# Software-pipelining of the layer-norm and gate phase on VectorE and ScalarE, plus two reorderings in the delta-rule step (TensorE tail, value convolution)

A Trainium2 kernel in raw Bass, reviewed for correctness before it was run.

## The reference

~~~python
import numpy as np
import jax
import jax.numpy as jnp
def _softmax(x, axis=-1):
    return jax.nn.softmax(x, axis=axis)
def _gelu(x):
    return jax.nn.gelu(x, approximate=True)
def _silu(x):
    return jax.nn.silu(x)
def _sigmoid(x):
    return jax.nn.sigmoid(x)
def _layernorm(x, axis=-1, eps=1e-05):
    m = jnp.mean(x, axis=axis, keepdims=True)
    v = jnp.var(x, axis=axis, keepdims=True)
    return (x - m) / jnp.sqrt(v + eps)
def _scatter_add(tgt, idx, src, axis=0):
    return tgt.at[idx].add(src)
def _segment_sum(src, seg, n):
    return jax.ops.segment_sum(src, seg, n)
kernel_name = 'mk_seq_preln_d1_jaxref_r4_15a2a5'
def setup_inputs(seed: int=0):
    np.random.seed(seed)
    _w = jnp.asarray
    def _L0_attn_setup():
        import jax, jax.numpy as jnp
        import numpy as np
        H, DK, DV, GG = (16, 128, 128, 16)
        NG = DK // GG
        SCALE = DK ** (-0.5)
        EPS = 1e-05
        def _short_conv(x, w):
            K = w.shape[1]
            xp = jnp.pad(x, ((0, 0), (K - 1, 0), (0, 0)))
            y = jax.lax.conv_general_dilated(xp, jnp.transpose(w)[:, None, :], (1,), 'VALID', dimension_numbers=('NWC', 'WIO', 'NWC'), feature_group_count=w.shape[0])
            return jax.nn.silu(y)
        def _l2norm(x, eps=1e-06):
            return x * jax.lax.rsqrt(jnp.sum(x * x, -1, keepdims=True) + eps)
        def _forward(hidden_states, Wq, Wk, Wv, conv_q, conv_k, conv_v, Wf1, Wf2, Wb, A_log, dt_bias, Wg, bg, norm_w, Wo):
            B, T, D = hidden_states.shape
            q = _short_conv(hidden_states @ Wq, conv_q).reshape(B, T, H, DK)
            k = _short_conv(hidden_states @ Wk, conv_k).reshape(B, T, H, DK)
            v = _short_conv(hidden_states @ Wv, conv_v).reshape(B, T, H, DV)
            q = _l2norm(q) * SCALE
            k = _l2norm(k)
            g_grouped = (hidden_states @ Wf1 @ Wf2).reshape(B, T, H, NG)
            g_eff = -jnp.exp(A_log)[:, None] * jax.nn.softplus(g_grouped + dt_bias.reshape(H, NG))
            g_eff = jnp.repeat(g_eff, GG, axis=-1)
            beta = jax.nn.sigmoid(hidden_states @ Wb)
            def step(S, inp):
                qt, kt, vt, gt, bt = inp
                S = S * jnp.exp(gt)[..., None]
                err = jnp.einsum('bhk,bhkv->bhv', kt, S)
                delta = bt[..., None] * (vt - err)
                S = S + kt[..., None] * delta[:, :, None, :]
                ot = jnp.einsum('bhk,bhkv->bhv', qt, S)
                return (S, ot)
            tm = lambda x: jnp.moveaxis(x, 1, 0)
            S0 = jnp.zeros((B, H, DK, DV), hidden_states.dtype)
            _, o = jax.lax.scan(step, S0, (tm(q), tm(k), tm(v), tm(g_eff), tm(beta)))
            o = jnp.moveaxis(o, 0, 1)
            gate = (hidden_states @ Wg + bg).reshape(B, T, H, DV)
            y = o * jax.nn.silu(gate)
            y = y * jax.lax.rsqrt(jnp.mean(y * y, -1, keepdims=True) + EPS) * norm_w
            return y.reshape(B, T, H * DV) @ Wo
        key = jax.random.key(seed)
        ks = jax.random.split(key, 16)
        B, T, D = (2, 256, 512)
        KD, VD = (H * DK, H * DV)
        init = lambda k, sh: jax.random.normal(k, sh, jnp.float32) * 0.02
        return {'hidden_states': jax.random.normal(ks[0], (B, T, D), jnp.float32), 'Wq': init(ks[1], (D, KD)), 'Wk': init(ks[2], (D, KD)), 'Wv': init(ks[3], (D, VD)), 'conv_q': init(ks[4], (KD, 4)), 'conv_k': init(ks[5], (KD, 4)), 'conv_v': init(ks[6], (VD, 4)), 'Wf1': init(ks[7], (D, DV)), 'Wf2': init(ks[8], (DV, H * NG)), 'Wb': init(ks[9], (D, H)), 'A_log': jnp.log(jax.random.uniform(ks[10], (H,), jnp.float32, 1.0, 16.0)), 'dt_bias': jnp.zeros((H * NG,), jnp.float32), 'Wg': init(ks[11], (D, VD)), 'bg': jnp.zeros((VD,), jnp.float32), 'norm_w': jnp.ones((DV,), jnp.float32), 'Wo': init(ks[12], (VD, D))}
    _L0_attn_in = _L0_attn_setup()
    def _L0_ffn_setup():
        import jax, jax.numpy as jnp
        import numpy as np
        D_MODEL = 512
        D_FF = 352
        N_EXPERTS = 6
        TOP_K = 2
        B, S = (8, 1024)
        key = jax.random.key(seed)
        ks = jax.random.split(key, 6)
        x = jax.random.normal(ks[0], (B, S, D_MODEL), dtype=jnp.float32)
        W1 = jax.random.normal(ks[1], (N_EXPERTS, D_MODEL, D_FF), dtype=jnp.float32) * 0.02
        b1 = jax.random.normal(ks[2], (N_EXPERTS, D_FF), dtype=jnp.float32) * 0.02
        W2 = jax.random.normal(ks[3], (N_EXPERTS, D_FF, D_MODEL), dtype=jnp.float32) * 0.02
        b2 = jax.random.normal(ks[4], (N_EXPERTS, D_MODEL), dtype=jnp.float32) * 0.02
        gate_W = jax.random.normal(ks[5], (N_EXPERTS, D_MODEL), dtype=jnp.float32) * 0.02
        return {'x': x, 'gate_W': gate_W, 'W1': W1, 'b1': b1, 'W2': W2, 'b2': b2}
    _L0_ffn_in = _L0_ffn_setup()
    _d = {'L0_attn_hidden_states': _L0_attn_in['hidden_states'], 'L0_attn_Wq': _L0_attn_in['Wq'], 'L0_attn_Wk': _L0_attn_in['Wk'], 'L0_attn_Wv': _L0_attn_in['Wv'], 'L0_attn_conv_q': _L0_attn_in['conv_q'], 'L0_attn_conv_k': _L0_attn_in['conv_k'], 'L0_attn_conv_v': _L0_attn_in['conv_v'], 'L0_attn_Wf1': _L0_attn_in['Wf1'], 'L0_attn_Wf2': _L0_attn_in['Wf2'], 'L0_attn_Wb': _L0_attn_in['Wb'], 'L0_attn_A_log': _L0_attn_in['A_log'], 'L0_attn_dt_bias': _L0_attn_in['dt_bias'], 'L0_attn_Wg': _L0_attn_in['Wg'], 'L0_attn_bg': _L0_attn_in['bg'], 'L0_attn_norm_w': _L0_attn_in['norm_w'], 'L0_attn_Wo': _L0_attn_in['Wo'], 'L0_ffn_gate_W': _L0_ffn_in['gate_W'], 'L0_ffn_W1': _L0_ffn_in['W1'], 'L0_ffn_b1': _L0_ffn_in['b1'], 'L0_ffn_W2': _L0_ffn_in['W2'], 'L0_ffn_b2': _L0_ffn_in['b2']}
    _x0 = _d['L0_attn_hidden_states']
    _d['L0_attn_hidden_states'] = jax.random.normal(jax.random.fold_in(jax.random.key(seed), 1), (4, 1024, 512), dtype=_x0.dtype)
    del _x0
    return _d
def reference(L0_attn_hidden_states, L0_attn_Wq, L0_attn_Wk, L0_attn_Wv, L0_attn_conv_q, L0_attn_conv_k, L0_attn_conv_v, L0_attn_Wf1, L0_attn_Wf2, L0_attn_Wb, L0_attn_A_log, L0_attn_dt_bias, L0_attn_Wg, L0_attn_bg, L0_attn_norm_w, L0_attn_Wo, L0_ffn_gate_W, L0_ffn_W1, L0_ffn_b1, L0_ffn_W2, L0_ffn_b2):
    def _L0_attn_ref(hidden_states, Wq, Wk, Wv, conv_q, conv_k, conv_v, Wf1, Wf2, Wb, A_log, dt_bias, Wg, bg, norm_w, Wo):
        import jax, jax.numpy as jnp
        import numpy as np
        H, DK, DV, GG = (16, 128, 128, 16)
        NG = DK // GG
        SCALE = DK ** (-0.5)
        EPS = 1e-05
        def _short_conv(x, w):
            K = w.shape[1]
            xp = jnp.pad(x, ((0, 0), (K - 1, 0), (0, 0)))
            y = jax.lax.conv_general_dilated(xp, jnp.transpose(w)[:, None, :], (1,), 'VALID', dimension_numbers=('NWC', 'WIO', 'NWC'), feature_group_count=w.shape[0])
            return jax.nn.silu(y)
        def _l2norm(x, eps=1e-06):
            return x * jax.lax.rsqrt(jnp.sum(x * x, -1, keepdims=True) + eps)
        def _forward(hidden_states, Wq, Wk, Wv, conv_q, conv_k, conv_v, Wf1, Wf2, Wb, A_log, dt_bias, Wg, bg, norm_w, Wo):
            B, T, D = hidden_states.shape
            q = _short_conv(hidden_states @ Wq, conv_q).reshape(B, T, H, DK)
            k = _short_conv(hidden_states @ Wk, conv_k).reshape(B, T, H, DK)
            v = _short_conv(hidden_states @ Wv, conv_v).reshape(B, T, H, DV)
            q = _l2norm(q) * SCALE
            k = _l2norm(k)
            g_grouped = (hidden_states @ Wf1 @ Wf2).reshape(B, T, H, NG)
            g_eff = -jnp.exp(A_log)[:, None] * jax.nn.softplus(g_grouped + dt_bias.reshape(H, NG))
            g_eff = jnp.repeat(g_eff, GG, axis=-1)
            beta = jax.nn.sigmoid(hidden_states @ Wb)
            def step(S, inp):
                qt, kt, vt, gt, bt = inp
                S = S * jnp.exp(gt)[..., None]
                err = jnp.einsum('bhk,bhkv->bhv', kt, S)
                delta = bt[..., None] * (vt - err)
                S = S + kt[..., None] * delta[:, :, None, :]
                ot = jnp.einsum('bhk,bhkv->bhv', qt, S)
                return (S, ot)
            tm = lambda x: jnp.moveaxis(x, 1, 0)
            S0 = jnp.zeros((B, H, DK, DV), hidden_states.dtype)
            _, o = jax.lax.scan(step, S0, (tm(q), tm(k), tm(v), tm(g_eff), tm(beta)))
            o = jnp.moveaxis(o, 0, 1)
            gate = (hidden_states @ Wg + bg).reshape(B, T, H, DV)
            y = o * jax.nn.silu(gate)
            y = y * jax.lax.rsqrt(jnp.mean(y * y, -1, keepdims=True) + EPS) * norm_w
            return y.reshape(B, T, H * DV) @ Wo
        return _forward(hidden_states, Wq, Wk, Wv, conv_q, conv_k, conv_v, Wf1, Wf2, Wb, A_log, dt_bias, Wg, bg, norm_w, Wo)
    def _L0_ffn_ref(x, gate_W, W1, b1, W2, b2):
        import jax, jax.numpy as jnp
        import numpy as np
        D_MODEL = 512
        D_FF = 352
        N_EXPERTS = 6
        TOP_K = 2
        B, S = (8, 1024)
        gate_logits = jnp.einsum('bd,ed->be', x.mean(axis=1), gate_W)
        gate_probs = jax.nn.softmax(gate_logits, axis=-1)
        topk_vals, topk_idx = jax.lax.top_k(gate_probs, TOP_K)
        topk_vals = topk_vals / topk_vals.sum(axis=-1, keepdims=True)
        W1g = W1[topk_idx]
        b1g = b1[topk_idx]
        W2g = W2[topk_idx]
        b2g = b2[topk_idx]
        h = jnp.einsum('bsd,bkdf->bksf', x, W1g) + b1g[:, :, None, :]
        h = jax.nn.gelu(h, approximate=False)
        eo = jnp.einsum('bksf,bkfd->bksd', h, W2g) + b2g[:, :, None, :]
        return jnp.einsum('bk,bksd->bsd', topk_vals, eo)
    x = L0_attn_hidden_states
    x = x + _L0_attn_ref(_layernorm(x, axis=-1), L0_attn_Wq, L0_attn_Wk, L0_attn_Wv, L0_attn_conv_q, L0_attn_conv_k, L0_attn_conv_v, L0_attn_Wf1, L0_attn_Wf2, L0_attn_Wb, L0_attn_A_log, L0_attn_dt_bias, L0_attn_Wg, L0_attn_bg, L0_attn_norm_w, L0_attn_Wo)
    x = x + _L0_ffn_ref(_layernorm(x, axis=-1), L0_ffn_gate_W, L0_ffn_W1, L0_ffn_b1, L0_ffn_W2, L0_ffn_b2)
    return x
_drawn_inputs = setup_inputs
def setup_inputs(seed=0):
    import zlib
    import numpy as np
    out = dict(_drawn_inputs(seed))
    spreads = {'L0_attn_dt_bias': (0.0, 0.8), 'L0_attn_bg': (0.0, 0.8), 'L0_attn_norm_w': (1.0, 0.6)}
    factors = {'L0_attn_Wq': 8.0,
     'L0_attn_Wk': 8.0,
     'L0_attn_Wv': 8.0,
     'L0_attn_conv_q': 8.0,
     'L0_attn_conv_k': 8.0,
     'L0_attn_conv_v': 8.0,
     'L0_attn_Wf1': 8.0,
     'L0_attn_Wf2': 8.0,
     'L0_attn_Wb': 8.0,
     'L0_attn_A_log': 8.0,
     'L0_attn_Wg': 8.0,
     'L0_attn_Wo': 8.0,
     'L0_ffn_b1': 64.0,
     'L0_ffn_b2': 28.308,
     'L0_ffn_gate_W': 4.872,
     'L0_ffn_W1': 6.223,
     'L0_ffn_W2': 5.695}
    for name, (base, spread) in spreads.items():
        noise = np.random.default_rng([zlib.crc32(name.encode()), seed]).standard_normal(out[name].shape)
        drawn = base * np.exp(spread * noise) if base else spread * noise
        out[name] = jnp.asarray(drawn.astype(out[name].dtype))
    for name, factor in factors.items():
        out[name] = (out[name] * factor).astype(out[name].dtype)
    return out
~~~

## The kernel before

This version passed the check below.

Parts that the change does not touch are left out, as marked.

~~~python
from contextlib import ExitStack
import concourse.bass as bass
from concourse import mybir
P = 128
F32 = mybir.dt.float32
F32R = mybir.dt.float32r
I32 = mybir.dt.int32
U32 = mybir.dt.uint32
ALU = mybir.AluOpType
ACT = mybir.ActivationFunctionType
AX_X = mybir.AxisListType.X
class Step:
    def __init__(self, par_a=None, a=None, ja=None, a_first=False, par_m=None, m=None, jm=None, m_first=False,
                 par_b=None, b=None, h=None, j=None, ends=False):
        self.par_a, self.a, self.ja, self.a_first = par_a, a, ja, a_first
        self.par_m, self.m, self.jm, self.m_first = par_m, m, jm, m_first
        self.par_b, self.b, self.h, self.j, self.ends = par_b, b, h, j, ends
class Signal:
    def __init__(self, sem, per):
        self.sem, self.per = sem, per
    def at(self, unit, k):
        return unit * self.per + k
# ... lines 23 to 25 left out
def preln_delta_moe(nc, x, Wq, Wk, Wv, conv_q, conv_k, conv_v, Wf1, Wf2, Wb, A_log, dt_bias, Wg, bg,
                    norm_w, Wo, gate_W, W1, b1, W2, b2, out):
    B, T, D = x.shape
    H = A_log.shape[0]
    HC = Wq.shape[1]
    NG = Wf2.shape[1] // H
    GG = P // NG
    KC = D // P
    J = T // P
    UC = B * P
    TAPS = conv_q.shape[1]
    HALO = TAPS - 1
    LEVELS = 7
    SCALE = float(P) ** -0.5
    L2_EPS, LN_EPS = 1e-6, 1e-5
    E, _, FF = W1.shape
    FCH = [(0, 128), (128, 128), (256, FF - 256)]
    NF = len(FCH)
    assert HC == H * P and UC == 512 and H * NG == P and H % 2 == 0 and J % 2 == 0 and J > 2 and 256 < FF <= 384
    TINY, GRAIN = 2.0 ** -80, 2.0 ** 46
    assert 1 << LEVELS == P
    y_scratch = nc.dram_tensor("y_scratch", [J, B, P, H, P], F32, kind="Internal").ap()
    beta_scratch = nc.dram_tensor("beta_scratch", [H, J, UC], F32, kind="Internal").ap()
    decay_scratch = nc.dram_tensor("decay_scratch", [H, NG, J, UC], F32, kind="Internal").ap()
    with ExitStack() as whole:
        bank = [whole.enter_context(nc.psum_tensor(f"bank{i}", [P, 512], F32)) for i in range(8)]
        ident = whole.enter_context(nc.sbuf_tensor("ident", [P, P], F32))
        ones = whole.enter_context(nc.sbuf_tensor("ones", [P, P], F32))
        ln_eps = whole.enter_context(nc.sbuf_tensor("ln_eps", [P, 1], F32))
# ... lines 55 to 58 left out
def attention(nc, ctx, env):
# ... lines 60 to 67 left out
    def sb(name, shape, dt=F32):
        return ctx.enter_context(nc.sbuf_tensor(name, shape, dt))
    def sem(name):
        return ctx.enter_context(nc.semaphore(name))
# ... lines 72 to 81 left out
    ZI = sb("ZI", [P, LEVELS - 1, UC], F32R)
    norm_w_col = sb("norm_w_col", [P, 1])
    l2_eps = sb("l2_eps", [P, 1])
    with ExitStack() as c0:
        def sb0(name, shape, dt=F32):
            return c0.enter_context(nc.sbuf_tensor(name, shape, dt))
        def sem0(name):
            return c0.enter_context(nc.semaphore(name))
# ... lines 90 to 94 left out
        rate_col = sb0("rate_col", [P, 1])
        xt = [sb0(f"xt{p}", [P, B, D]) for p in range(2)]
        stats = sb0("stats", [P, B, 6])
        mv = sb0("mv", [P, B, 2])
        log_var = sb0("log_var", [P, B])
        rstd = sb0("rstd", [P, B])
        f1_sb = sb0("f1_sb", [P, UC])
        b_exp = sb0("b_exp", [H, UC])
        b_den = sb0("b_den", [H, UC])
        b_out = sb0("b_out", [H, UC])
        z = sb0("z", [P, UC])
        z_abs = sb0("z_abs", [P, UC])
        z_exp = sb0("z_exp", [P, UC])
        z_s = sb0("z_s", [P, UC])
        z_s2 = sb0("z_s2", [P, UC])
        z_sum = sb0("z_sum", [P, UC])
        softplus = sb0("softplus", [P, UC])
        decay = sb0("decay", [P, UC])
        consts_loaded = sem0("consts_loaded")
        x_loaded = [sem0(f"x_loaded{p}") for p in range(2)]
        pool_steps = sem0("pool_steps")
        ln_steps = sem0("ln_steps")
        xn_ready = sem0("xn_ready")
        x_transposed = sem0("x_transposed")
        xT_ready = sem0("xT_ready")
        beta_logits_done = sem0("beta_logits_done")
        beta_exp_ready = sem0("beta_exp_ready")
        beta_steps = sem0("beta_steps")
        f1_done = sem0("f1_done")
        f1_ready = sem0("f1_ready")
        f2_done = sem0("f2_done")
        sp_act_steps = sem0("sp_act_steps")
        sp_vec_steps = sem0("sp_vec_steps")
        softplus_ready = sem0("softplus_ready")
        rate_steps = sem0("rate_steps")
        z_exp_ready = sem0("z_exp_ready")
        waits_passed0 = sem0("waits_passed0")
        decay_ready = sem0("decay_ready")
        scratch_stored = sem0("scratch_stored")
        NCONST = 5 + NG
        ATANH = [2.0 / n for n in range(1, 16, 2)]
        SP_STEPS = 4 + len(ATANH)
        block = c0.enter_context(nc.Block())
        @block.sync
        def _(sp):
            x_chunks = x.rearrange("b (j t) d -> j t b d", t=P)
            for p in range(2):
                sp.dma_start(xt[p][:], x_chunks[p]).then_inc(x_loaded[p], 16)
            sp.dma_start(wf1[:], Wf1.rearrange("(k p) f -> p k f", p=P)).then_inc(consts_loaded, 16)
            sp.dma_start(wf2[:], Wf2).then_inc(consts_loaded, 16)
# ... lines 145 to 147 left out
            for g in range(NG):
                sp.dma_start(alog_col[g::NG, :], A_log.rearrange("(c o) -> c o", o=1)).then_inc(consts_loaded, 16)
            sp.sem_inc(scratch_stored, 32)
            def store(j):
                sp.wait_ge(beta_steps, j * 2 + 2)
                sp.dma_start(beta_scratch[:, bass.ds(j, 1), :].rearrange("h a c -> h (a c)"),
                             b_out[:]).then_inc(scratch_stored, 16)
                sp.wait_ge(decay_ready, j + 1)
                sp.dma_start(decay_scratch.rearrange("h g j c -> (h g) j c")[:, bass.ds(j, 1), :]
                             .rearrange("h a c -> h (a c)"), decay[:]).then_inc(scratch_stored, 16)
            with sp.Fori(0, J // 2 - 1) as jj:
                for p in range(2):
                    j = sp.snap(jj * 2 + p)
                    sp.wait_ge(x_transposed, j * KC + KC)
                    sp.dma_start(xt[p][:], x_chunks[bass.ds(j + 2, 1)].rearrange("a t b d -> (a t) b d")) \
                        .then_inc(x_loaded[p], 16)
                    store(j)
            for j in range(J - 2, J):
                store(j)
            sp.wait_ge(scratch_stored, 32 * (J + 1))
        @block.gpsimd
        def _(pool):
# ... lines 170 to 179 left out
            nc.gpsimd.memset(state[:], 0.0)
            pool.wait_ge(pool_steps, 3)
            nc.gpsimd.tensor_copy(ident_r[:], ident[:])
            each = ident[:].unsqueeze(1).to_broadcast([P, B, P])
            nc.gpsimd.tensor_copy(ident_each[:].rearrange("p (b t) -> p b t", b=B), each)
            nc.gpsimd.tensor_scalar(all_pairs[:, 0].rearrange("p (b t) -> p b t", b=B), each, -1.0, None, ALU.mult)
            for l in range(LEVELS - 1):
                nc.gpsimd.tensor_copy(ZI[:, l].rearrange("p (b t) -> p b t", b=B), each)
            for l in range(LEVELS):
                nc.gpsimd.tensor_scalar(pairs[:, l].rearrange("p (b t) -> p b t", b=B), each, 0.0, None, ALU.mult)
            for l in range(LEVELS):
                half, blocks = 1 << l, P >> (l + 1)
                m = level_mask[:, l, :].rearrange("p (b m s) -> p b m s", b=B, m=blocks)
                nc.gpsimd.affine_select(out=m, in_=m, compare_op=ALU.is_ge, fill=0.0, base=0,
                                        pattern=[[0, B], [-2 * half, blocks], [0, half]],
                                        channel_multiplier=1).then_inc(pool_steps, 1)
                pool.wait_ge(pool_steps, 4 + 2 * l)
                nc.gpsimd.affine_select(out=m, in_=m, compare_op=ALU.is_ge, fill=0.0, base=half - 1,
                                        pattern=[[0, B], [2 * half, blocks], [0, half]],
                                        channel_multiplier=-1).then_inc(pool_steps, 1)
        @block.vector
        def _(dve):
            dve.wait_ge(rate_steps, 1)
            nc.vector.tensor_scalar(rate_col[:], alog_col[:], -1.0, None, ALU.mult).then_inc(rate_steps, 1)
            with dve.Fori(0, J // 2) as jj:
                for p in range(2):
                    j = dve.snap(jj * 2 + p)
                    dve.wait_ge(x_loaded[p], jj * 16 + 16)
                    for b in range(B):
                        last = nc.vector.bn_stats(stats[:, b, :], xt[p][:, b, :])
                    last.then_inc(ln_steps, 1)
                    wait_apart(dve, ln_steps, j * 4 + 1, waits_passed0)
                    for b in range(B):
                        last = nc.vector.bn_aggr(mv[:, b, :], stats[:, b, :])
                    last.then_inc(ln_steps, 1)
                    dve.wait_ge(ln_steps, j * 4 + 4)
                    for b in range(B):
                        last = nc.vector.tensor_scalar(xt[p][:, b, :], xt[p][:, b, :], mv[:, b, 0:1], rstd[:, b:b + 1],
                                                       ALU.subtract, ALU.mult)
                    last.then_inc(xn_ready, 1)
                    dve.wait_ge(beta_exp_ready, j + 1)
                    nc.vector.tensor_scalar(b_den[:], b_exp[:], 1.0, None, ALU.add).then_inc(beta_steps, 1)
                    dve.wait_ge(beta_steps, j * 2 + 1)
                    dve.wait_ge(scratch_stored, j * 32 + 32)
                    nc.vector.reciprocal(b_out[:], b_den[:]).then_inc(beta_steps, 1)
                    n = j * SP_STEPS
                    def chained(k, ins):
                        ins.then_inc(sp_vec_steps, 1)
                        dve.wait_ge(sp_vec_steps, n + k)
                    dve.wait_ge(z_exp_ready, j + 1)
                    chained(1, nc.vector.tensor_scalar(z_s[:], z_exp[:], 2.0, None, ALU.add))
                    chained(2, nc.vector.reciprocal(z_s[:], z_s[:]))
                    chained(3, nc.vector.tensor_tensor(z_s[:], z_s[:], z_exp[:], ALU.mult))
                    chained(4, nc.vector.tensor_tensor(z_s2[:], z_s[:], z_s[:], ALU.mult))
                    chained(5, nc.vector.tensor_scalar(z_sum[:], z_s2[:], ATANH[-1], None, ALU.mult))
                    for k, c in enumerate(ATANH[-2:0:-1]):
                        chained(6 + k, nc.vector.scalar_tensor_tensor(z_sum[:], z_sum[:], c, z_s2[:], ALU.add, ALU.mult))
                    chained(SP_STEPS, nc.vector.scalar_tensor_tensor(z_sum[:], z_sum[:], ATANH[0], z_s[:], ALU.add, ALU.mult))
                    nc.vector.scalar_tensor_tensor(softplus[:], z[:], 0.0, z_sum[:], ALU.max,
                                                   ALU.add).then_inc(softplus_ready, 1)
        @block.scalar
        def _(act):
            nc.scalar.preload_act_table_set("natural_log_exp_and_others")
            act.wait_ge(consts_loaded, 16 * NCONST)
            nc.scalar.activation(alog_col[:], alog_col[:], ACT.Exp).then_inc(rate_steps, 1)
            act.wait_ge(rate_steps, 2)
            act.wait_ge(pool_steps, 3)
            with act.Fori(0, J) as j:
                act.wait_ge(ln_steps, j * 4 + 2)
                nc.scalar.activation(log_var[:], mv[:, :, 1], ACT.Ln, bias=ln_eps[:, 0:1]).then_inc(ln_steps, 1)
                act.wait_ge(ln_steps, j * 4 + 3)
                nc.scalar.activation(rstd[:], log_var[:], ACT.Exp, scale=-0.5).then_inc(ln_steps, 1)
                for k in range(KC):
                    act.wait_ge(x_transposed, j * KC + (k + 1))
                    nc.scalar.activation(xT[:, k, bass.ds(j * UC, UC)], bank[k][:], ACT.Copy).then_inc(xT_ready, 1)
                act.wait_ge(beta_logits_done, j + 1)
                nc.scalar.activation(b_exp[:], bank[5][0:H, :], ACT.Exp, scale=-1.0).then_inc(beta_exp_ready, 1)
                act.wait_ge(f1_done, j + 1)
                nc.scalar.activation(f1_sb[:], bank[4][:], ACT.Copy).then_inc(f1_ready, 1)
                act.wait_ge(f2_done, j + 1)
                nc.scalar.activation(z[:], bank[6][:], ACT.Identity, bias=dt_col[:, 0:1]).then_inc(sp_act_steps, 1)
                act.wait_ge(sp_act_steps, j * 2 + 1)
                nc.scalar.activation(z_abs[:], z[:], ACT.Abs).then_inc(sp_act_steps, 1)
                act.wait_ge(sp_act_steps, j * 2 + 2)
                nc.scalar.activation(z_exp[:], z_abs[:], ACT.Exp, scale=-1.0).then_inc(z_exp_ready, 1)
                act.wait_ge(softplus_ready, j + 1)
                act.wait_ge(scratch_stored, j * 32 + 32)
                nc.scalar.activation(decay[:], softplus[:], ACT.Exp, scale=rate_col[:, 0:1]).then_inc(decay_ready, 1)
        @block.tensor
        def _(pe):
            pe.wait_ge(pool_steps, 2)
            pe.wait_ge(consts_loaded, 16 * NCONST)
            with pe.Fori(0, J // 2) as jj:
                for p in range(2):
                    j = pe.snap(jj * 2 + p)
                    pe.wait_ge(xn_ready, j + 1)
                    for k in range(KC):
                        for b in range(B):
                            last = nc.tensor.transpose(bank[k][:, b * P:(b + 1) * P], xt[p][:, b, k * P:(k + 1) * P],
                                                       ident[:])
                        last.then_inc(x_transposed, 1)
                    pe.wait_ge(xT_ready, j * KC + KC)
                    for k in range(KC):
                        last = nc.tensor.matmul(bank[5][0:H, :], wb[:, k, :], xT[:, k, bass.ds(j * UC, UC)],
                                                start=k == 0, stop=k == KC - 1)
                    last.then_inc(beta_logits_done, 1)
                    for k in range(KC):
                        last = nc.tensor.matmul(bank[4][:], wf1[:, k, :], xT[:, k, bass.ds(j * UC, UC)],
                                                start=k == 0, stop=k == KC - 1)
                    last.then_inc(f1_done, 1)
                    pe.wait_ge(f1_ready, j + 1)
                    nc.tensor.matmul(bank[6][:], wf2[:], f1_sb[:], start=True, stop=True).then_inc(f2_done, 1)
    weights = [sb(f"weights{p}", [P, 4, KC, P]) for p in range(2)]
    taps = [sb(f"taps{p}", [P, 3, TAPS]) for p in range(2)]
    bg_col = [sb(f"bg_col{p}", [P, 1]) for p in range(2)]
    pre = sb("pre", [P, 3, B, HALO + P])
# ... lines 296 to 305 left out
    KQ = sb("KQ", [P, 2, UC])
    KQ_scan = sb("KQ_scan", [P, 2, UC])
    KR = sb("KR", [P, UC])
    total = [decay_u] + [sb(f"total{l}", [P, UC >> l]) for l in range(1, LEVELS + 1)]
    X = sb("X", [P, UC], F32R)
# ... lines 311 to 322 left out
    HEAD_LOADS = 8
    REFINEMENTS = 2
# ... lines 325 to 346 left out
    qk_halo_ready, v_halo_ready = signal("qk_halo_ready", 1), signal("v_halo_ready", 1)
    qk_conv_steps, v_conv_steps = signal("qk_conv_steps", 2 * TAPS), signal("v_conv_steps", TAPS)
    state_ready = signal("state_ready", 1)
    chunk_decay_ready = signal("chunk_decay_ready", 1)
# ... lines 351 to 394 left out
    def walk(eng, step):
        step(Step(par_a=0, a=0, ja=0, a_first=True))
        step(Step(par_a=0, a=1, ja=1, par_m=0, m=0, jm=0, m_first=True))
        def head(h, par, last):
            with eng.Fori(0, J - 2) as j:
                b = eng.snap(h * J + j)
                step(Step(par_a=par, a=b + 2, ja=j + 2, par_m=par, m=b + 1, jm=j + 1, par_b=par, b=b, h=h, j=j))
# ... lines 402 to 418 left out
    def _(sp):
# ... lines 420 to 444 left out
        def load_next(h, par):
            wait(sp, gate_ready, h * J - 1, 1)
            wait(sp, v_conv_steps, h * J - 1, TAPS)
            load_head(h + 1, 1 - par)
        sp.wait_ge(head_loaded, 16 * HEAD_LOADS)
# ... lines 450 to 458 left out
    def _(pe):
        def step(s):
# ... lines 461 to 516 left out
            def inverse_z(l):
# ... lines 518 to 523 left out
                for i in range(B):
                    last = nc.tensor.matmul(bank[5][:, half_cols(i)], pairs[:, l, cols(i)], halves(T_inv[:, cols(i)], l, 0),
                                            start=True, stop=True)
                last.then_inc(z_done.sem, 1)
            def inverse_xt(l):
# ... lines 529 to 535 left out
                if l < LEVELS - 1:
                    for i in range(B):
                        last = nc.tensor.matmul(bank[7][:, half_cols(i)], X[:, cols(i)], halves(ZI[:, l - 1, cols(i)], l, 0),
                                                start=True, stop=True)
                    last.then_inc(t_done.sem, 1)
                for i in range(B):
                    last = nc.tensor.matmul(bank[6][:, half_cols(i)], ZI[:, l - 1, cols(i)], halves(X[:, cols(i)], l, 1),
                                            start=True, stop=True)
                last.then_inc(x_done.sem, 1)
            def sums(which):
# ... lines 546 to 550 left out
                elif m is not None:
                    wait(pe, sums_taken, m, 2)
                    if b is not None:
                        pe.wait_ge(y_sums_free, b + 1)
                nc.tensor.matmul(bank[2][:], ones[:], squares[:, which, :], start=True, stop=True).then_inc(sums_done.sem, 1)
            def apply_inverse(to):
                for i in range(B):
                    last = nc.tensor.matmul(bank[5][:, cols(i)], X[:, cols(i)], to[:, cols(i)], start=True, stop=True)
                return last
            def refine(n):
# ... lines 561 to 568 left out
                for i in range(B):
                    last = nc.tensor.matmul(bank[7][:, cols(i)], pairs_scan[:, 0, cols(i)], delta[:, cols(i)], start=True,
                                            stop=True)
                last.then_inc(product_done.sem, 1)
            def correct_by_residual(n):
# ... lines 574 to 604 left out
            if b is not None:
                wait(pe, v_silu_ready, b, 1)
                wait(pe, scan_ready, b, 1)
                for i in range(B):
                    nc.tensor.matmul(bank[7][:, cols(i)], v_u[:, cols(i)], ident[:], start=True, stop=False)
                    last = nc.tensor.matmul(bank[7][:, cols(i)], KQ_scan[:, 0, cols(i)], state[:, cols(i)], start=False,
                                            stop=True)
                last.then_inc(u_done.sem, 1)
            level(5)
            inverse_xt(6)
            project(3, (0,))
            if b is not None:
                wait(pe, x_ready, b, LEVELS - 1)
                for i in range(B):
                    last = nc.tensor.matmul(bank[6][:, cols(i)], state[:, cols(i)], KQ_scan[:, 1, cols(i)], start=i == 0,
                                            stop=False, skip_group_check=True)
                last.then_inc(o_state_done.sem, 1)
            if b is not None:
                wait(pe, u_ready, b, 1)
                apply_inverse(U_r).then_inc(delta_done.sem, 1)
            project(3, (1,))
            refine(0)
            level(6)
            correct_by_residual(0)
            project(3, (2,))
            refine(1)
            sums(1)
            correct_by_residual(1)
            project(3, (3,))
            if b is not None:
                wait(pe, delta_refined, b, REFINEMENTS)
                for i in range(B):
                    last = nc.tensor.matmul(bank[6][:, cols(i)], delta[:, cols(i)], pairs_scan[:, 1, cols(i)], start=False,
                                            stop=i == B - 1, skip_group_check=True)
                last.then_inc(o_done.sem, 1)
                for i in range(B):
                    last = nc.tensor.matmul(bank[7][:, cols(i)], k_rows[:, cols(i)], delta[:, cols(i)], start=True, stop=True)
                last.then_inc(s_done.sem, 1)
            if m is not None:
                wait(pe, keys_scaled, m, LEVELS)
                wait(pe, pairs_ready, m, LEVELS)
                for i in range(B):
                    last = nc.tensor.transpose(bank[4][:, cols(i)], KR[:, cols(i)], ident[:])
                last.then_inc(k_transposed.sem, 1)
            transpose_pairs()
            if b is not None:
                if a is not None:
                    wait(pe, sums_taken, a, 2)
                wait(pe, y_sq_ready, b, 1)
                nc.tensor.matmul(bank[2][:], mean_ones[:], y_sq[:], start=True, stop=True).then_inc(y_sums_done.sem, 1)
        walk(pe, step)
    @block.vector
    def _(dve):
        dve.sem_inc(state_ready.sem, 1)
        def step(s):
            a, m, b = s.a, s.m, s.b
            def halo(u, first, before, steps, per, rows, ready):
                if u is None:
                    return
                if before is not None:
                    wait(dve, steps, before, per)
                if first:
                    nc.vector.memset(pre[:, rows, :, 0:HALO], 0.0).then_inc(ready.sem, 1)
                else:
                    nc.vector.tensor_copy(pre[:, rows, :, 0:HALO], pre[:, rows, :, P:P + HALO]).then_inc(ready.sem, 1)
            def convolve(w, which=range(TAPS)):
                u, before, par = (a, m, s.par_a) if w < 2 else (m, b, s.par_m)
                if u is None:
                    return
                steps, n = (qk_conv_steps, w * TAPS) if w < 2 else (v_conv_steps, 0)
                if 0 in which:
                    if w < 2:
                        wait(dve, qk_pre_ready, u, w + 1)
                    else:
                        wait(dve, v_pre_ready, u, 1)
# ... lines 680 to 686 left out
                for t in which:
# ... lines 688 to 690 left out
                    nc.vector.scalar_tensor_tensor(conv[:, w], pre[:, w, :, t:t + P], taps[par][:, w, t:t + 1], conv[:, w],
                                                   ALU.mult, ALU.add).then_inc(steps.sem, 1)
            def scale(l):
                if m is None:
# ... lines 695 to 730 left out
            def first_inverse():
                if m is None:
                    return
                wait(dve, t_done, m, 1)
                nc.vector.tensor_tensor(T_inv[:], bank[7][:], ident_each[:], ALU.add).then_inc(t1_ready.sem, 1)
            def add_identity_to_z(l):
                if b is None:
                    return
                wait(dve, z_done, b, l)
                nc.vector.tensor_tensor(halves(ZI[:, l - 1], l, 0),
                                        bank[5][:, 0:UC // 2].rearrange("p (m s) -> p m s", s=1 << l),
                                        halves(ident_each[:], l, 0), ALU.add).then_inc(zi_ready.sem, 1)
            def take_residual(n):
                if b is None:
                    return
                wait(dve, product_done, b, n + 1)
                if n == 0:
                    wait(dve, u_kept, b, 1)
                nc.vector.tensor_tensor(residual[:], bank[7][:], U_sb[:], ALU.add).then_inc(residual_ready.sem, 1)
            def correct_delta(n):
                if b is None:
                    return
                wait(dve, correction_done, b, n + 1)
                if n >= 1:
                    wait(dve, delta_refined, b, n)
                nc.vector.tensor_tensor(delta[:], delta[:], bank[5][:], ALU.add).then_inc(delta_refined.sem, 1)
            def unit_inputs():
                if a is None:
                    return
                wait(dve, rnorm_ready, a, 2)
                wait(dve, unit_loaded, a, 32)
                nc.vector.tensor_tensor(k_hat[:], silu[:, 1], rnorm[:, 1], ALU.mult)
                nc.vector.scalar_tensor_tensor(q_hat[:], silu[:, 0], SCALE, rnorm[:, 0], ALU.mult,
                                               ALU.mult).then_inc(hats_ready.sem, 1)
                wait(dve, hats_ready, a, 1)
                if m is not None:
                    wait(dve, k_transposed, m, 1)
                nc.vector.tensor_tensor(KR[:], k_hat[:], beta_u[:], ALU.mult)
                if m is not None:
                    wait(dve, scan_ready, m, 1)
                nc.vector.scalar_tensor_tensor(KQ[:, 0], k_hat[:], -1.0, decay_u[:], ALU.mult, ALU.mult)
                nc.vector.tensor_tensor(KQ[:, 1], q_hat[:], decay_u[:], ALU.mult).then_inc(unit_ready.sem, 1)
            halo(a, s.a_first, m, qk_conv_steps, 2 * TAPS, slice(0, 2), qk_halo_ready)
            halo(m, s.m_first, b, v_conv_steps, TAPS, slice(2, 3), v_halo_ready)
            add_identity_to_z(1)
            keep_diagonal()
            scale(0)
            keep_pairs(0)
            for l in range(1, LEVELS - 1):
                add_identity_to_z(l + 1)
                scale(l)
                keep_pairs(l)
                if l >= 2:
                    convolve(l // 2 - 1, range(l % 2 * 2, l % 2 * 2 + 2))
            convolve(2)
            take_residual(0)
            scale(LEVELS - 1)
            correct_delta(0)
            keep_pairs(LEVELS - 1)
            take_residual(1)
            correct_delta(1)
            if b is not None:
                wait(dve, o_done, b, 1)
                wait(dve, gate_ready, b, 1)
                nc.vector.tensor_tensor(yg[:], bank[6][:], gate[:], ALU.mult).then_inc(yg_ready.sem, 1)
                wait(dve, s_done, b, 1)
                if s.ends:
                    nc.vector.memset(state[:], 0.0).then_inc(state_ready.sem, 1)
                else:
                    wait(dve, chunk_decay_ready, b, 1)
                    for i in range(B):
                        last = nc.vector.scalar_tensor_tensor(state[:, cols(i)], state[:, cols(i)], chunk_decay[:, i:i + 1],
                                                              bank[7][:, cols(i)], ALU.mult, ALU.add)
                    last.then_inc(state_ready.sem, 1)
            if m is not None:
                wait(dve, scaled, m, LEVELS)
                if b is not None:
                    dve.wait_ge(state_ready.sem, b + 2)
                nc.vector.tensor_copy(chunk_decay[:], total[LEVELS][:]).then_inc(chunk_decay_ready.sem, 1)
            unit_inputs()
            first_inverse()
            if b is not None:
                wait(dve, y_rn_ready, b, 1)
                dve.wait_ge(y_stored, b * 16 + 16)
                nc.vector.scalar_tensor_tensor(y_out[:], yg[:], norm_w_col[:, 0:1], y_rn[:], ALU.mult,
                                               ALU.mult).then_inc(y_ready.sem, 1)
        walk(dve, step)
    @block.scalar
    def _(act):
        act.sem_inc(y_stored, 16)
        act.sem_inc(y_sums_free, 1)
        def step(s):
# ... lines 823 to 834 left out
            def silu_squares(w):
                if a is None:
                    return
                wait(act, qk_conv_steps, a, (w + 1) * TAPS)
                if w == 0 and m is not None:
                    wait(act, unit_ready, m, 1)
# ... lines 841 to 844 left out
            def silu_v():
                if b is None:
                    return
                wait(act, v_conv_steps, b, TAPS)
                nc.scalar.activation(v_u[:], conv[:, 2].rearrange("p b t -> p (b t)"),
                                     ACT.Silu).then_inc(v_silu_ready.sem, 1)
# ... lines 851 to 932 left out
    def _(pool):
# ... lines 934 to 944 left out
        def step(s):
# ... lines 946 to 949 left out
            wait_apart(pool, t_done.sem, t_done.at(s.m, 1), pool_waits_passed)
            nc.gpsimd.tensor_tensor(X[:], pairs[:, 0], ident_each[:], ALU.add).then_inc(x1_ready.sem, 1)
        walk(pool, step)
def mixture(nc, ctx, env):
# ... lines 954 to 957 left out
    TOP = 2
    HALF_T = T // 2
    HALVES = T // 512
    GROUPS = HALVES * TOP * NF
    LAST = FCH[-1][1]
    def sb(name, shape, dt=F32):
        return ctx.enter_context(nc.sbuf_tensor(name, shape, dt))
    def sem(name):
        return ctx.enter_context(nc.semaphore(name))
# ... lines 967 to 1025 left out
    EXPERT_LOADS = 16 * TOP * 6
    ROUTE_STEPS = 7
    block = ctx.enter_context(nc.Block())
    @block.sync
    def _(sp):
        sp.dma_start(wo[:], Wo.rearrange("(h v) d -> v h d", v=P)).then_inc(consts_loaded, 16)
        for k in range(KC):
            sp.dma_start(gate_w[:, k, :], gate_W.rearrange("e (k p) -> p k e", p=P)[:, k, :],
                         allow_slow_non_contiguous=True).then_inc(consts_loaded, 16)
        with sp.Fori(0, B) as b:
            for j in range(J):
# ... lines 1037 to 1042 left out
            for n in range(TOP):
# ... lines 1044 to 1046 left out
                sp.dma_start(b1_col[:, n, 0:2], b1[at, 0:256].rearrange("a (c p) -> p (a c)", p=P),
                             allow_slow_non_contiguous=True).then_inc(experts_loaded, 16)
                sp.dma_start(b1_col[0:LAST, n, 2:3], b1[at, 256:FF].rearrange("a p -> p a"),
                             allow_slow_non_contiguous=True).then_inc(experts_loaded, 16)
                sp.dma_start(w2[:, n, 0:2], W2[at, 0:256, :].rearrange("a (c p) d -> p (a c) d", p=P)).then_inc(experts_loaded, 16)
                sp.dma_start(w2[0:LAST, n, 2], W2[at, 256:FF, :].rearrange("a p d -> (a p) d")).then_inc(experts_loaded, 16)
                sp.dma_start(b2_row[:, n], b2[at, :]).then_inc(experts_loaded, 16)
    @block.tensor
    def _(pe):
        def transpose_tile(b, j):
            pe.wait_ge(xn_ready, b * J + (j + 1))
            if j >= 2:
                pe.wait_ge(xnT_ready, b * J + (j - 1))
# ... lines 1060 to 1063 left out
        with pe.Fori(0, B) as b:
# ... lines 1065 to 1076 left out
            pe.wait_ge(share_ready, b + 1)
            nc.tensor.matmul(bank[3][:, 0:TOP], ones[0:1, :], share[:], start=True, stop=True).then_inc(share_spread, 1)
            pe.wait_ge(experts_loaded, b * EXPERT_LOADS + EXPERT_LOADS)
            g = 0
# ... lines 1081 to 1103 left out
    def _(dve):
# ... lines 1105 to 1107 left out
        with dve.Fori(0, B) as b:
            for j in range(J):
# ... lines 1110 to 1112 left out
                dve.wait_ge(tile_loaded[p], b * (16 * J) + 32 * (j // 2 + 1))
                nc.vector.tensor_tensor(x1[:, j], bank[p][:], x_in[p][:], ALU.add).then_inc(x1_ready, 1)
                dve.wait_ge(x1_ready, b * J + (j + 3))
                nc.vector.bn_stats(stats[:], x1[:, j]).then_inc(ln_steps, 1)
                wait_apart(dve, ln_steps, b * (4 * J) + (4 * j + 1), dve_waits_passed)
                nc.vector.bn_aggr(mv[:], stats[:]).then_inc(ln_steps, 1)
                dve.wait_ge(ln_steps, b * (4 * J) + (4 * j + 4))
                if j >= 2:
                    dve.wait_ge(xn_transposed, b * J + (j - 1))
                nc.vector.tensor_scalar(xn[p][:], x1[:, j], mv[:, 0:1], rstd[:], ALU.subtract, ALU.mult).then_inc(xn_ready, 1)
            dve.wait_ge(xnT_ready, b * J + J)
            nc.vector.tensor_reduce(token_sum[:], xnT[:], AX_X, ALU.add).then_inc(token_sum_ready, 1)
            R = ROUTE_STEPS
            steps = [0]
            def chained(ins):
                ins.then_inc(route_steps, 1)
                steps[0] += 1
                wait_apart(dve, route_steps, b * R + steps[0], dve_waits_passed)
# ... lines 1131 to 1151 left out
            nc.vector.scalar_tensor_tensor(b2_mix[:], b2_row[:, 1], share[:, 1:2], b2_part[:], ALU.mult,
                                           ALU.add).then_inc(w2_ready, 1)
            for j in range(J):
                dve.wait_ge(ffn_done, b * J + (j + 1))
                dve.wait_ge(out_stored[j % 2], b * (8 * J) + 16 * (j // 2 + 1))
                nc.vector.tensor_tensor(o_out[j % 2][:], bank[6 + j % 2][:], x1[:, j], ALU.add).then_inc(o_ready, 1)
    @block.scalar
    def _(act):
        for p in range(2):
            act.sem_inc(out_stored[p], 16)
        with act.Fori(0, B) as b:
            nc.scalar.preload_act_table_set("natural_log_exp_and_others")
            for j in range(J):
                act.wait_ge(ln_steps, b * (4 * J) + (4 * j + 2))
                nc.scalar.activation(log_var[:], mv[:, 1:2], ACT.Ln, bias=ln_eps[:, 0:1]).then_inc(ln_steps, 1)
                act.wait_ge(ln_steps, b * (4 * J) + (4 * j + 3))
                nc.scalar.activation(rstd[:], log_var[:], ACT.Exp, scale=-0.5).then_inc(ln_steps, 1)
                act.wait_ge(xn_transposed, b * J + (j + 1))
                nc.scalar.activation(xnT[:, :, j * P:(j + 1) * P], bank[2 + j % 2][:].rearrange("p (k t) -> p k t", k=KC),
# ... lines 1171 to 1188 left out
_INS = ["hidden_states", "Wq", "Wk", "Wv", "conv_q", "conv_k", "conv_v", "Wf1", "Wf2", "Wb", "A_log", "dt_bias", "Wg",
        "bg", "norm_w", "Wo"]
_INS = ["L0_attn_" + n for n in _INS] + ["L0_ffn_" + n for n in ("gate_W", "W1", "b1", "W2", "b2")]
def kernel(**inputs):
# ... lines 1193 to 1198 left out
    for name in _INS:
        a = _np.ascontiguousarray(inputs[name])
        arrays[f"in_{name}"] = a
        args.append(nc.dram_tensor(f"in_{name}", a.shape, _mybir.dt.from_np(a.dtype), kind="ExternalInput").ap())
    shape = inputs["L0_attn_hidden_states"].shape
    args.append(nc.dram_tensor("out_0", shape, _mybir.dt.from_np(_np.dtype("float32")), kind="ExternalOutput").ap())
# ... lines 1205 to 1208 left out
~~~

## The change

In the first phase, VectorE now runs the layer norm of chunk j+1 before the beta and softplus work of chunk j. ScalarE is split into `inverse_std`, `chunk` and `decays`, so that the decay of chunk j-1 is produced inside chunk j and TensorE gets its next input sooner. In the recurrent step, TensorE issues the output-norm sums before `transpose_pairs()`. The last two taps of the value convolution move behind the delta corrections, which shortens the critical path through `delta`. The arithmetic is meant to be identical.

~~~diff
--- before.py
+++ after.py
@@ -200,72 +200,97 @@
         @block.vector
         def _(dve):
             dve.wait_ge(rate_steps, 1)
             nc.vector.tensor_scalar(rate_col[:], alog_col[:], -1.0, None, ALU.mult).then_inc(rate_steps, 1)
-            with dve.Fori(0, J // 2) as jj:
+            def layer_norm(j, p, loads):
+                dve.wait_ge(x_loaded[p], loads)
+                for b in range(B):
+                    last = nc.vector.bn_stats(stats[:, b, :], xt[p][:, b, :])
+                last.then_inc(ln_steps, 1)
+                wait_apart(dve, ln_steps, j * 4 + 1, waits_passed0)
+                if not isinstance(j, int) or j > 0:
+                    wait_apart(dve, xn_ready, j, waits_passed0)
+                for b in range(B):
+                    last = nc.vector.bn_aggr(mv[:, b, :], stats[:, b, :])
+                last.then_inc(ln_steps, 1)
+                dve.wait_ge(ln_steps, j * 4 + 4)
+                for b in range(B):
+                    last = nc.vector.tensor_scalar(xt[p][:, b, :], xt[p][:, b, :], mv[:, b, 0:1], rstd[:, b:b + 1],
+                                                   ALU.subtract, ALU.mult)
+                last.then_inc(xn_ready, 1)
+            def gates(j):
+                dve.wait_ge(beta_exp_ready, j + 1)
+                nc.vector.tensor_scalar(b_den[:], b_exp[:], 1.0, None, ALU.add).then_inc(beta_steps, 1)
+                dve.wait_ge(beta_steps, j * 2 + 1)
+                dve.wait_ge(scratch_stored, j * 32 + 32)
+                nc.vector.reciprocal(b_out[:], b_den[:]).then_inc(beta_steps, 1)
+                n = j * SP_STEPS
+                def chained(k, ins):
+                    ins.then_inc(sp_vec_steps, 1)
+                    dve.wait_ge(sp_vec_steps, n + k)
+                dve.wait_ge(z_exp_ready, j + 1)
+                chained(1, nc.vector.tensor_scalar(z_s[:], z_exp[:], 2.0, None, ALU.add))
+                chained(2, nc.vector.reciprocal(z_s[:], z_s[:]))
+                chained(3, nc.vector.tensor_tensor(z_s[:], z_s[:], z_exp[:], ALU.mult))
+                chained(4, nc.vector.tensor_tensor(z_s2[:], z_s[:], z_s[:], ALU.mult))
+                chained(5, nc.vector.tensor_scalar(z_sum[:], z_s2[:], ATANH[-1], None, ALU.mult))
+                for k, c in enumerate(ATANH[-2:0:-1]):
+                    chained(6 + k, nc.vector.scalar_tensor_tensor(z_sum[:], z_sum[:], c, z_s2[:], ALU.add, ALU.mult))
+                chained(SP_STEPS, nc.vector.scalar_tensor_tensor(z_sum[:], z_sum[:], ATANH[0], z_s[:], ALU.add, ALU.mult))
+                nc.vector.scalar_tensor_tensor(softplus[:], z[:], 0.0, z_sum[:], ALU.max,
+                                               ALU.add).then_inc(softplus_ready, 1)
+            layer_norm(0, 0, 16)
+            with dve.Fori(0, J // 2 - 1) as jj:
                 for p in range(2):
                     j = dve.snap(jj * 2 + p)
-                    dve.wait_ge(x_loaded[p], jj * 16 + 16)
-                    for b in range(B):
-                        last = nc.vector.bn_stats(stats[:, b, :], xt[p][:, b, :])
-                    last.then_inc(ln_steps, 1)
-                    wait_apart(dve, ln_steps, j * 4 + 1, waits_passed0)
-                    for b in range(B):
-                        last = nc.vector.bn_aggr(mv[:, b, :], stats[:, b, :])
-                    last.then_inc(ln_steps, 1)
-                    dve.wait_ge(ln_steps, j * 4 + 4)
-                    for b in range(B):
-                        last = nc.vector.tensor_scalar(xt[p][:, b, :], xt[p][:, b, :], mv[:, b, 0:1], rstd[:, b:b + 1],
-                                                       ALU.subtract, ALU.mult)
-                    last.then_inc(xn_ready, 1)
-                    dve.wait_ge(beta_exp_ready, j + 1)
-                    nc.vector.tensor_scalar(b_den[:], b_exp[:], 1.0, None, ALU.add).then_inc(beta_steps, 1)
-                    dve.wait_ge(beta_steps, j * 2 + 1)
-                    dve.wait_ge(scratch_stored, j * 32 + 32)
-                    nc.vector.reciprocal(b_out[:], b_den[:]).then_inc(beta_steps, 1)
-                    n = j * SP_STEPS
-                    def chained(k, ins):
-                        ins.then_inc(sp_vec_steps, 1)
-                        dve.wait_ge(sp_vec_steps, n + k)
-                    dve.wait_ge(z_exp_ready, j + 1)
-                    chained(1, nc.vector.tensor_scalar(z_s[:], z_exp[:], 2.0, None, ALU.add))
-                    chained(2, nc.vector.reciprocal(z_s[:], z_s[:]))
-                    chained(3, nc.vector.tensor_tensor(z_s[:], z_s[:], z_exp[:], ALU.mult))
-                    chained(4, nc.vector.tensor_tensor(z_s2[:], z_s[:], z_s[:], ALU.mult))
-                    chained(5, nc.vector.tensor_scalar(z_sum[:], z_s2[:], ATANH[-1], None, ALU.mult))
-                    for k, c in enumerate(ATANH[-2:0:-1]):
-                        chained(6 + k, nc.vector.scalar_tensor_tensor(z_sum[:], z_sum[:], c, z_s2[:], ALU.add, ALU.mult))
-                    chained(SP_STEPS, nc.vector.scalar_tensor_tensor(z_sum[:], z_sum[:], ATANH[0], z_s[:], ALU.add, ALU.mult))
-                    nc.vector.scalar_tensor_tensor(softplus[:], z[:], 0.0, z_sum[:], ALU.max,
-                                                   ALU.add).then_inc(softplus_ready, 1)
+                    layer_norm(j + 1, 1 - p, jj * 16 + 16 * (p + 1))
+                    gates(j)
+            layer_norm(J - 1, 1, 8 * J)
+            gates(J - 2)
+            gates(J - 1)
         @block.scalar
         def _(act):
             nc.scalar.preload_act_table_set("natural_log_exp_and_others")
             act.wait_ge(consts_loaded, 16 * NCONST)
             nc.scalar.activation(alog_col[:], alog_col[:], ACT.Exp).then_inc(rate_steps, 1)
             act.wait_ge(rate_steps, 2)
             act.wait_ge(pool_steps, 3)
-            with act.Fori(0, J) as j:
+            def inverse_std(j):
                 act.wait_ge(ln_steps, j * 4 + 2)
                 nc.scalar.activation(log_var[:], mv[:, :, 1], ACT.Ln, bias=ln_eps[:, 0:1]).then_inc(ln_steps, 1)
                 act.wait_ge(ln_steps, j * 4 + 3)
                 nc.scalar.activation(rstd[:], log_var[:], ACT.Exp, scale=-0.5).then_inc(ln_steps, 1)
+            def chunk(j, first):
                 for k in range(KC):
                     act.wait_ge(x_transposed, j * KC + (k + 1))
                     nc.scalar.activation(xT[:, k, bass.ds(j * UC, UC)], bank[k][:], ACT.Copy).then_inc(xT_ready, 1)
                 act.wait_ge(beta_logits_done, j + 1)
+                if not first:
+                    act.wait_ge(beta_steps, j * 2 - 1)
                 nc.scalar.activation(b_exp[:], bank[5][0:H, :], ACT.Exp, scale=-1.0).then_inc(beta_exp_ready, 1)
                 act.wait_ge(f1_done, j + 1)
                 nc.scalar.activation(f1_sb[:], bank[4][:], ACT.Copy).then_inc(f1_ready, 1)
+                if not first:
+                    decays(j - 1)
                 act.wait_ge(f2_done, j + 1)
                 nc.scalar.activation(z[:], bank[6][:], ACT.Identity, bias=dt_col[:, 0:1]).then_inc(sp_act_steps, 1)
                 act.wait_ge(sp_act_steps, j * 2 + 1)
                 nc.scalar.activation(z_abs[:], z[:], ACT.Abs).then_inc(sp_act_steps, 1)
                 act.wait_ge(sp_act_steps, j * 2 + 2)
                 nc.scalar.activation(z_exp[:], z_abs[:], ACT.Exp, scale=-1.0).then_inc(z_exp_ready, 1)
+            def decays(j):
                 act.wait_ge(softplus_ready, j + 1)
                 act.wait_ge(scratch_stored, j * 32 + 32)
                 nc.scalar.activation(decay[:], softplus[:], ACT.Exp, scale=rate_col[:, 0:1]).then_inc(decay_ready, 1)
+            inverse_std(0)
+            chunk(0, True)
+            inverse_std(1)
+            with act.Fori(0, J - 2) as jj:
+                j = act.snap(jj + 1)
+                chunk(j, False)
+                inverse_std(j + 1)
+            chunk(J - 1, False)
+            decays(J - 1)
         @block.tensor
         def _(pe):
             pe.wait_ge(pool_steps, 2)
             pe.wait_ge(consts_loaded, 16 * NCONST)
@@ -645,14 +670,14 @@
                 wait(pe, pairs_ready, m, LEVELS)
                 for i in range(B):
                     last = nc.tensor.transpose(bank[4][:, cols(i)], KR[:, cols(i)], ident[:])
                 last.then_inc(k_transposed.sem, 1)
-            transpose_pairs()
             if b is not None:
                 if a is not None:
                     wait(pe, sums_taken, a, 2)
                 wait(pe, y_sq_ready, b, 1)
                 nc.tensor.matmul(bank[2][:], mean_ones[:], y_sq[:], start=True, stop=True).then_inc(y_sums_done.sem, 1)
+            transpose_pairs()
         walk(pe, step)
     @block.vector
     def _(dve):
         dve.sem_inc(state_ready.sem, 1)
@@ -781,15 +806,16 @@
                 scale(l)
                 keep_pairs(l)
                 if l >= 2:
                     convolve(l // 2 - 1, range(l % 2 * 2, l % 2 * 2 + 2))
-            convolve(2)
+            convolve(2, range(2))
             take_residual(0)
             scale(LEVELS - 1)
             correct_delta(0)
             keep_pairs(LEVELS - 1)
             take_residual(1)
             correct_delta(1)
+            convolve(2, range(2, TAPS))
             if b is not None:
                 wait(dve, o_done, b, 1)
                 wait(dve, gate_ready, b, 1)
                 nc.vector.tensor_tensor(yg[:], bank[6][:], gate[:], ALU.mult).then_inc(yg_ready.sem, 1)
~~~

## The check

The check is the build for the chip, then a run in the instruction-level simulator with its race detector on. The run must end, and the outputs must be finite and agree with the reference within bounds. The ways it can end:

A. it passes
B. a data race: two accesses to the same memory (SBUF, PSUM or DRAM) that nothing orders, a PSUM bank conflict among them
C. a semaphore race: a wait that different increments can meet, or an increment or clear that is not ordered with a wait and can change what the wait sees
D. deadlock or hang: instructions wait on each other for ever, whether the build finds the cycle, the simulator stops, or the run times out
E. NaN or inf turns up in an output or on the way
F. wrong values: finite, but they differ from the reference by more than the check allows
G. a read of memory that was never written or still holds another tile's data, or an access out of bounds
H. the build refuses the kernel: no space, an operand or instruction that the hardware rules do not allow, or a check of the builder such as low-precision accumulation
I. the chip stops the program with an error

## The review, before the run

J = 8, KC = 4, TAPS = 4.

**Phase 0 trips.** VectorE runs LN(0), then for j = 0..5 LN(j+1) and gates(j), then LN(7), gates(6), gates(7). ScalarE runs inverse_std 0..7, chunk 0..7 and decays 0..7, each once.

Load counts:
- LN(2jj+1) waits `x_loaded[1]` for 16(jj+1).
- LN(2jj+2) waits `x_loaded[0]` for 16jj+32.
- LN(7) waits for 8*J = 64, the fourth load of `xt[1]`.

All match the SP queue.

**Deadlock in phase 0.**
- LN(j+1) needs inverse_std(j+1), which follows chunk(j). Chunk(j) holds decays(j-1), which needs gates(j-1). VectorE issues gates(j-1) before LN(j+1).
- gates(j) waits `scratch_stored` for 32j+32. That needs store(j-1), hence decays(j-1) in chunk(j), hence only gates(j-1) and LN(j).
- The load of chunk j+2 follows store(j-1) and x_transposed(j), both earlier than LN(j+2).
- At the tail, gates(7) needs 256. Store(6) supplies it from decays(6) in chunk(7), which needs only LN(7) and gates(6). No cycle.

**Buffers that lost their old ordering.**
- `b_exp`: b_exp(j) used to follow softplus(j-1). It now has `act.wait_ge(beta_steps, j * 2 - 1)`, the count after b_den(j-1). Exact.
- `mv`: bn_aggr(j) must follow the normalise(j-1) that reads it as a scalar. `wait_apart(dve, xn_ready, j, waits_passed0)` covers it and is skipped only for j = 0.
- `rstd`: Exp(j+1) follows ln_steps 4(j+1)+2, hence bn_aggr(j+1), hence normalise(j).
- `z`, `z_exp`: decays(j-1) waits softplus_ready = j before z(j) is written.
- `softplus`, `z_sum`: gates(j) waits z_exp_ready j+1, which ScalarE raises after decays(j-1).
- `b_den`: the chained `sp_vec_steps` waits retire the previous reciprocal first.
- `decay`, `b_out`: the scratch_stored waits are kept.

**Semaphores.** `ln_steps` takes increments from two engines. LN(j) waits 4j+4 before its normalise, so stats(j+1) cannot add early and each threshold has one possible source. beta(j) is stored only after VectorE has seen 32j+32, so it cannot stand in for a missing decay store.

**PSUM in phase 0.** TensorE refills banks 0–3 after `xT_ready` of the chunk before. It refills bank 5 after `xT_ready` of its own chunk, which ScalarE raises behind the previous b_exp. Bank 4 is held by `f1_ready`. Bank 6 is held by the next `f1_ready`, which ScalarE issues behind z. The ScalarE order of those reads is unchanged.

**TensorE tail.** The sums matmul now blocks on `y_sq_ready` before `transpose_pairs()`.
- VectorE issues `yg` before `first_inverse`, whose `t_done` wait is the visible consumer of the transposes. The pool waits on `t_done` only to write X.
- `k_transposed`, which `unit_inputs` needs, still precedes both.
- A cycle would need ScalarE to wait on the transposes before producing y_sq. Its body is partly left out, but the visible writes that wait for the transposes (T_inv and X) feed TensorE.
- VectorE waits `t_done` before the next step rewrites `pairs`, so the old place of `y_sums_done` is not needed as a fence.

**Value convolution.** The split uses the same `which` mechanism that q and k already use as (0,2) and (2,4).
- The t = 0 waits stay in the first half, and all four `v_conv_steps` are still issued in order.
- `silu_v` reads the result one step later with a full TAPS wait. The halo copy and `load_next` also wait for TAPS.
- No visible instruction earlier in the same step waits for m's value convolution.

**Builder and numerics.** Subtracted loop expressions already occur (`h * J - 1`). `decays` is defined before the first call. No operand, shape or dtype changes, and no sum is reordered.

**Least trust.** The moved `transpose_pairs()`, because both its own waits and ScalarE's order around y_sq are left out.

A 88%, B 4%, C 2%, D 4%, E 0.3%, F 0.7%, G 0.3%, H 0.5%, I 0.2%

Forecast: A.

## The result

The version passed the check.

## Which parts matter

Each of these was run through the same check:

- the change without its part at lines 204 to 239 (from `with dve.Fori(0, J // 2) as jj:`) of the kernel before: passed the check
- the change without its part at lines 256 to 259 (from `nc.scalar.activation(b_exp[:], bank[5][0:H, :], ACT.Exp, scale=-1.0).t`) of the kernel before: failed with a data race ("RaceCondition: Single-core race (core 0) / WRITE(b_exp) without proper synchronization with prior op READ(b_exp) which is DVE instruction #26, but this WRITE is only synchronized with DVE instructions through #25. / Prior Instruction I-246 : DVE TensorScalarPtr wait:S[beta_exp_ready]>=R[DVE_tmp_224] out=[dt.float32@b_den_set:[[512, 16], [1, 512]]] in=[dt.float32@b_exp_set:[[512, 16], [1, 512]], 1] op0=AluOpType.add reverse0=False op1=AluOpType.bypass reverse1=False apply_transpose=False is_tensor_scalar_addr=False is_scalar_tensor_tensor=False is_tensor_")

## Why

The move that a run shows to matter is on ScalarE. In the earlier kernel each trip held `act.wait_ge(softplus_ready, j + 1)` before its last activation. VectorE issues softplus(j) after b_den(j), which reads `b_exp`, so that wait also protected `b_exp` before the next trip rewrote it. The new `chunk(j)` writes `b_exp` before it calls `decays(j - 1)`, so that cover is lost.

The replacement is `act.wait_ge(beta_steps, j * 2 - 1)`. Each gates call raises `beta_steps` twice, and b_den(j-1) makes the increment numbered 2(j-1)+1 = 2j-1. The threshold is therefore the completion of the last reader.

A run decides this. With the part at lines 256 to 259 left out, the check reported "WRITE(b_exp) without proper synchronization with prior op READ(b_exp) which is DVE instruction #26".

The numbers fit a count of VectorE's compute instructions. One writes `rate_col`. LN(0) and LN(1) have twelve each: four `bn_stats`, four `bn_aggr` and four `tensor_scalar`. That makes 25, so #26 is b_den(0). The furthest that ScalarE's b_exp(1) knows VectorE is `xn_ready` of LN(1), by way of TensorE, and that is #25. A threshold one lower would be met after reciprocal(j-2) and leave the same gap (not run).

The place of `decays(j - 1)` between the `f1_sb` copy and z(j) protects `z` and `z_exp`. Its `softplus_ready` wait puts softplus(j-1), the last reader of `z`, before the new write. The call placed after z(j) would drop that order (not run). In the other direction, gates(j) waits `z_exp_ready`, which ScalarE raises after decays(j-1) has read `softplus`.

On VectorE, layer norm j+1 now follows layer norm j with gates(j-1) in between instead of gates(j), and at the start with nothing. `mv` is read by normalise(j-1) and rewritten by `bn_aggr` of j. The new `wait_apart(dve, xn_ready, j, waits_passed0)` stands between them. No run leaves out that line alone, so its necessity is not shown. `rstd` is held by `ln_steps`: its next write follows bn_aggr(j+1), which follows normalise(j).

There is no deadlock in the first phase. VectorE issues gates(j-1), then LN(j+1), then gates(j). ScalarE issues decays(j-1) inside chunk(j), then inverse_std(j+1). The wait of LN(j+1) for inverse_std(j+1) reaches back through decays(j-1) to gates(j-1), which VectorE has already issued. gates(j) waits `scratch_stored` at 32j+32, which needs decays(j-1) and nothing later. The run with VectorE's old loop, the part at lines 204 to 239 left out, also passed. The new ScalarE order thus works with either VectorE order.

In the recurrent step, the value convolution still raises `v_conv_steps` four times in tap order. `silu_v` waits for all TAPS, and so does the halo copy. On TensorE, the `y_sq_ready` wait now stands before `transpose_pairs()`. VectorE issues `yg` before `first_inverse`, where it waits for `t_done`, so it does not close a cycle.

The evidence leaves some things open. No run shown leaves out the recurrent-step moves. The failing run does not show whether `decays(j - 1)` was removed together with the wait; its message shows only that the order on `b_exp` was gone.

## On a chip

The pass leaves open whether the new order is faster, since no timing is shown.

## The review in hindsight

The forecast was right. The step that decided it was the list of buffers that lost their old ordering, above all: "b_exp(j) used to follow softplus(j-1). It now has `act.wait_ge(beta_steps, j * 2 - 1)`, the count after b_den(j-1). Exact." The failing run with that part left out confirms that the old cover was gone, and the pass of the whole change agrees that the new wait supplies it.

The deadlock trace also holds, and the pass of the whole change agrees with it.

The review named the moved `transpose_pairs()` as the place of least trust. That was reasonable, because its waits are left out of the listing, but no run isolates it. The one part that a run shows to be load-bearing is the one with the `b_exp` wait, which the review had already closed by counting.

## What to carry to other kernels

When a loop is pipelined by moving a late wait, list every buffer that the wait protected without naming it. Here the softplus wait had also guarded `b_exp`, and leaving out the part with its replacement gave a data race. For each such buffer find the last reader, count which increment marks its completion, and compare that number with the new threshold. Then follow the semaphores from the writer and see how far into the reader's engine its knowledge reaches; one instruction short is a race.
